# A change to a kernel

A Trainium2 kernel in raw Bass. Each change is traced through the code before it is run; then its result is given, and at the end why.

## The inputs

From the reference program:

~~~python
kernel_name = 'mk_xattn_seq_d1_seqx_r4_36b155'
~~~

The reference program's inputs, by name, type and shape:

~~~text
x: float32 [1, 2048, 256]
ctx_768: float32 [1, 1601, 192]
L0_xattn_Wq1: float32 [256, 1024]
L0_xattn_Wk1: float32 [256, 1024]
L0_xattn_Wv1: float32 [256, 1024]
L0_xattn_Wo1: float32 [1024, 256]
L0_xattn_bo1: float32 [256]
L0_xattn_Wq2: float32 [256, 1024]
L0_xattn_Wk2: float32 [192, 1024]
L0_xattn_Wv2: float32 [192, 1024]
L0_xattn_Wo2: float32 [1024, 256]
L0_xattn_bo2: float32 [256]
L0_xattn_Wp: float32 [256, 2048]
L0_xattn_bp: float32 [2048]
L0_xattn_Wf: float32 [1024, 256]
L0_xattn_bf: float32 [256]
L0_xattn_g1: float32 [256]
L0_xattn_b1: float32 [256]
L0_xattn_g2: float32 [256]
L0_xattn_b2: float32 [256]
L0_xattn_g3: float32 [256]
L0_xattn_b3: float32 [256]
~~~

## The kernel

This version passes the check below. Parts that the changes do not touch are left out, as marked.

~~~python
from contextlib import ExitStack
import concourse.bass as bass
from concourse import mybir
FP32 = mybir.dt.float32
FP32R = mybir.dt.float32r
ALU = mybir.AluOpType
ACT = mybir.ActivationFunctionType
AX = mybir.AxisListType
P = 128
HALF = P // 2
BANK = 512
TOKENS, DIM, CTX_TOKENS, CTX_DIM = 2048, 256, 1601, 192
HEADS, HEAD_DIM = 16, 64
# ... lines 14 to 17 left out
DIM_TILES = DIM // P
TOKEN_TILES = TOKENS // P
CHUNKS = TOKENS // BANK
PAIRS = HEADS // 2
UNITS = PAIRS * CHUNKS
PERIOD = 2 * CHUNKS
Q_TILES = BANK // P
MAX_TILES = 2 * Q_TILES * 4
# ... lines 26 to 28 left out
FF_TILES = FF // P
class Unit:
    def __init__(self, u, i=None):
        self.u, self.i = u, i
        self.chunk = u % CHUNKS
        self.parity = u % 2
        self.pair_parity = (u // CHUNKS) % 2
        self.first = u == 0 and i is None
        self.has_next = i is not None or u < UNITS - 1
        self.has_next_pair = i is not None or u < UNITS - CHUNKS
    def at(self, value, per_period):
        return value if self.i is None else self.i * per_period + value
def units(eng):
    yield Unit(0)
    loops = (UNITS - 1) // PERIOD
    with eng.Fori(0, loops) as i:
        for u in range(1, PERIOD + 1):
            yield Unit(u, i)
    for u in range(1 + loops * PERIOD, UNITS):
        yield Unit(u)
class Attention:
    def __init__(self, name, keys, key_chunks, max_chunks, key_rows, slots, max_steps, dve_adds):
        self.name, self.keys = name, keys
        self.steps = -(-keys // P)
        self.tile_keys = [min(P, keys - t * P) for t in range(self.steps)]
        self.key_chunks = key_chunks
# ... lines 55 to 58 left out
        each = -(-MAX_TILES // (hi - lo))
        self.max_at = {t: [] for t in range(self.steps)}
# ... lines 61 to 66 left out
        self.number, n = {}, 0
# ... lines 68 to 78 left out
        self.period_jobs = self.number[PERIOD + 1, "q"] - self.number[1, "q"]
        self.all_jobs = n
    def jobs_at(self, unit, t):
        names = []
        for slot, name in self.slots:
            if slot == t:
                if name in ("q", "row0", "row1") and not unit.has_next:
                    continue
                if name in ("kv0", "kv1"):
                    if not unit.has_next_pair:
                        continue
                    which = 2 * (unit.chunk % 2) + int(name[2])
                    name = ("k" if unit.chunk < 2 else "v") + str(which)
                if name in ("sum", "y0", "y1") and unit.first:
                    continue
                names.append(name)
        return names
    def job(self, unit, name):
        return unit.at(self.number[unit.u, name], self.period_jobs)
    def step(self, unit, t):
        return unit.at(unit.u * self.steps + t, PERIOD * self.steps)
    def adder(self, unit, t):
        back = 0 if t >= 0 else 1
        s = t + back * self.steps
        for kind, adds in (("dve", self.dve_adds), ("pool", self.pool_adds)):
            for n, group in enumerate(adds):
                if s in group:
                    return kind, unit.at((unit.u - back) * len(adds) + n + 1, PERIOD * len(adds))
def wait(eng, sem, value):
    if not isinstance(value, int) or value > 0:
        eng.wait_ge(sem, value)
def xattn_block(nc, x, ctx_768, Wq1, Wk1, Wv1, Wo1, bo1, Wq2, Wk2, Wv2, Wo2, bo2, Wp, bp, Wf, bf,
# ... lines 111 to 123 stand in the diff
    x_dram = x.rearrange("b (t p) d -> p (b t) d", p=P)
    out_dram = out.rearrange("b (t p) d -> p (b t) d", p=P)
    ctx_rows = ctx_768.rearrange("b t d -> (b t) d")
    wq_dram = [w.rearrange("(c p) n -> p c n", p=P) for w in (Wq1, Wq2)]
    wo_dram = [w.rearrange("(r p) n -> p r n", p=P) for w in (Wo1, Wo2)]
    ctx = ExitStack()
    with ctx:
        def sb(name, shape, dtype=FP32, stack=ctx):
            return stack.enter_context(nc.sbuf_tensor(name, shape, dtype))
        def sem(name):
            return ctx.enter_context(nc.semaphore(name))
        x_sb = sb("x_sb", [P, TOKEN_TILES, DIM])
        xn_t = sb("xn_t", [P, DIM_TILES, TOKENS])
        ctx_t = sb("ctx_t", [P, 2, CTX_TOKENS])
        q_hi = [[sb(f"q_hi{b}{a}", [P, BANK], FP32R) for a in range(2)] for b in range(2)]
        q_lo = [[sb(f"q_lo{b}{a}", [HALF + 1, BANK], FP32R) for a in range(2)] for b in range(2)]
        v_sb = sb("v_sb", [P, 2, TOKEN_TILES, P])
        probs = sb("probs", [P, RING, 2, BANK])
        pool_sum = sb("pool_sum", [P, 2, BANK])
        dve_sum = sb("dve_sum", [P, 2, 2, BANK])
        w_q = [[sb(f"w_q{l}{b}", [P, DIM_TILES, P]) for b in range(2)] for l in range(2)]
        w_k = [[sb(f"w_k{l}{b}", [P, DIM_TILES, P]) for b in range(2)] for l in range(2)]
        w_v = [[sb(f"w_v{l}{b}", [P, DIM_TILES, P]) for b in range(2)] for l in range(2)]
        w_o = [[sb(f"w_o{l}{b}", [P, DIM]) for b in range(2)] for l in range(2)]
        o_raw = sb("o_raw", [P, 2, BANK])
        o_norm = sb("o_norm", [P, BANK])
# ... lines 150 to 155 stand in the diff
        eps_col = sb("eps_col", [P, 1])
        gains = sb("gains", [P, 3, DIM_TILES])
        shifts = sb("shifts", [P, 3, DIM_TILES])
        bias_b = sb("bias_b", [P, 3, DIM])
        bp_sb = sb("bp_sb", [P, 2 * FF_TILES])
        stats = sb("stats", [P, TOKEN_TILES, 6])
        moments = sb("moments", [P, TOKEN_TILES, 2])
        std = sb("std", [P, TOKEN_TILES])
        rstd = sb("rstd", [P, TOKEN_TILES])
        attn_memory = ExitStack()
        k_hi_lo = [[sb(f"k_hi_lo{b}{a}", [P, TOKENS], FP32R, attn_memory) for a in range(2)] for b in range(2)]
        k_hi_one = [[sb(f"k_hi_one{b}{a}", [HALF + 1, TOKENS], FP32R, attn_memory) for a in range(2)]
                    for b in range(2)]
        attn_memory.close()
        w_p = sb("w_p", [P, DIM_TILES, 2 * FF])
        w_f = sb("w_f", [P, FF_TILES, DIM])
        gelu_sb = sb("gelu_sb", [P, 2, BANK])
        hidden = sb("hidden", [P, FF_TILES, BANK])
        xn_stage = probs[:, :, :, :].rearrange("p r a n -> p (r a n)").rearrange("p (t d) -> p t d", d=DIM)
        ctx_stage = v_sb[:, :, :, :].rearrange("p b t n -> p (b t n)")[:, 0:CTX_TILES * CTX_DIM].rearrange(
# ... lines 176 to 185 stand in the diff
        ff_loaded = sem("ff_loaded")
        qkv_loaded = [[sem(f"qkv_loaded{l}{b}") for b in range(2)] for l in range(2)]
        wo_loaded = [[sem(f"wo_loaded{l}{b}") for b in range(2)] for l in range(2)]
# ... lines 189 to 200 left out
        ctx_ready = sem("ctx_ready")
        bias_added = sem("bias_added")
        scores_ready = [sem(f"scores_ready{l}") for l in range(2)]
        probs_ready = [sem(f"probs_ready{l}") for l in range(2)]
        values_used = [sem(f"values_used{l}") for l in range(2)]
        max_tile_ready = [sem(f"max_tile_ready{l}") for l in range(2)]
        max_tile_taken = [sem(f"max_tile_taken{l}") for l in range(2)]
# ... lines 208 to 213 stand in the diff
        sums_merged = [sem(f"sums_merged{l}") for l in range(2)]
        out_copied = [sem(f"out_copied{l}") for l in range(2)]
        out_normed = [sem(f"out_normed{l}") for l in range(2)]
# ... lines 217 to 221 left out
        result_ready = sem("result_ready")
        out_stored = sem("out_stored")
        QKV_DMAS = [3, 5]
# ... lines 225 to 230 stand in the diff
            def load_qkv(l, b, cols):
                s = qkv_loaded[l][b]
                sp.dma_start(w_q[l][b][:, :, :], wq_dram[l][:, :, cols]).then_inc(s, 16)
                for w, dram in ((w_k, (Wk1, Wk2)[l]), (w_v, (Wv1, Wv2)[l])):
                    if l == 0:
                        sp.dma_start(w[l][b][:, :, :],
                                     dram.rearrange("(c p) n -> p c n", p=P)[:, :, cols]).then_inc(s, 16)
                    else:
                        for c, rows in enumerate(cross_attn.key_rows):
                            sp.dma_start(w[l][b][0:rows, c, :], dram[c * P:c * P + rows, cols]).then_inc(s, 16)
            for g in range(4):
                sp.dma_start(x_sb[:, 4 * g:4 * g + 4, :], x_dram[:, 4 * g:4 * g + 4, :]).then_inc(x_loaded[g], 16)
            for n, (g, b) in enumerate(((g1, b1), (g2, b2), (g3, b3))):
                sp.dma_start(gains[:, n, :], g.rearrange("(c p) -> p c", p=P), allow_slow_non_contiguous=True).then_inc(vec_loaded, 16)
                sp.dma_start(shifts[:, n, :], b.rearrange("(c p) -> p c", p=P), allow_slow_non_contiguous=True).then_inc(vec_loaded, 16)
            for n, b in enumerate((bo1, bo2, bf)):
                sp.dma_start(bias_b[:, n, :], b.partition_broadcast(P)).then_inc(vec_loaded, 16)
            sp.dma_start(bp_sb[:, :], bp.rearrange("(f p) -> p f", p=P), allow_slow_non_contiguous=True).then_inc(vec_loaded, 16)
            load_qkv(0, 0, slice(0, P))
            full = (CTX_TILES - 1) * P
            sp.dma_start(ctx_stage[:, 0:CTX_TILES - 1, :],
                         ctx_rows[0:full, :].rearrange("(t p) d -> p t d", p=P)).then_inc(ctx_loaded, 16)
            sp.dma_start(ctx_stage[0:CTX_LAST, CTX_TILES - 1, :], ctx_rows[full:CTX_TOKENS, :]).then_inc(ctx_loaded, 16)
            load_qkv(0, 1, slice(P, 2 * P))
            for l in range(2):
                for b in range(2):
# ... lines 257 to 273 stand in the diff
            with sp.Fori(0, CHUNKS) as q:
                sp.wait_ge(result_ready, q * 2 + 2)
                sp.dma_start(out_dram[:, bass.ds(q * 4, 4), :], x_sb[:, bass.ds(q * 4, 4), :]).then_inc(out_stored, 16)
            sp.wait_ge(out_stored, 16 * CHUNKS)
        @block.gpsimd
        def _(pool):
            nc.gpsimd.memset(ident[:, :], 0.0).then_inc(ident_zeroed, 1)
            pool.wait_ge(ident_zeroed, 1)
            nc.gpsimd.affine_select(out=ident[:, :], in_=ident[:, :], compare_op=ALU.not_equal, fill=1.0,
# ... lines 283 to 290 left out
            def attention(l, A):
                for unit in units(pool):
                    for n, group in enumerate(A.pool_adds):
                        s = group[-1]
                        rows = A.tile_keys[s]
                        slots = [(unit.u * A.steps + t) % RING for t in group]
                        if n == 0 and not unit.first:
                            pool.wait_ge(sums_merged[l], unit.at(unit.u, PERIOD))
                        if n > 0:
                            pool.wait_ge(pool_added[l], unit.at(unit.u * len(A.pool_adds) + n,
                                                                PERIOD * len(A.pool_adds)))
                        pool.wait_ge(probs_ready[l], unit.at(2 * (unit.u * A.steps + s) + 2, 2 * PERIOD * A.steps))
                        first = probs[0:rows, slots[0], :, :] if n == 0 else pool_sum[0:rows, :, :]
                        nc.gpsimd.tensor_tensor(pool_sum[0:rows, :, :], first, probs[0:rows, slots[-1], :, :],
                                                ALU.add).then_inc(pool_added[l], 1)
            add_bias(0)
            attention(0, self_attn)
            add_bias(1)
            attention(1, cross_attn)
            add_bias(2)
        @block.tensor
        def _(pe):
            def layer_norm(n):
                if n == 0:
                    pe.wait_ge(ident_ready, 1)
                for g in range(4):
                    for c in range(DIM_TILES):
                        k = 2 * g + c
# ... lines 319 to 325 stand in the diff
                pe.wait_ge(ctx_loaded, 32)
                for g in range(4):
                    for c, rows in enumerate(cross_attn.key_rows):
                        k = 2 * g + c
                        pe.wait_ge(xn_ready, 8)
                        wait(pe, ctx_ready, k - 3)
# ... lines 332 to 338 stand in the diff
                src = xn_t if l == 0 else ctx_t
                def scores(unit, t):
                    m = A.tile_keys[t]
# ... lines 342 to 357 stand in the diff
                    pe.wait_ge(probs_ready[l], unit.at(2 * (unit.u * A.steps + t) + 2, 2 * PERIOD * A.steps))
                    if t == 0 and not unit.first:
                        pe.wait_ge(out_copied[l], unit.at(unit.u, PERIOD))
                    for a in range(2):
                        last = nc.tensor.matmul(out_bank[a * HALF:(a + 1) * HALF, :],
                                                v_sb[0:m, unit.pair_parity, t, a * HALF:(a + 1) * HALF],
                                                probs[0:m, slot, a, :], start=(t == 0), stop=(t == A.steps - 1))
                    last.then_inc(values_used[l], 1)
                def max_tile(unit, n):
# ... lines 367 to 382 stand in the diff
                        chunk = nxt % CHUNKS
                        for c in range(DIM_TILES):
                            last = nc.tensor.matmul(work[:, :], w_q[l][(nxt // CHUNKS) % 2][:, c, :],
                                                    xn_t[:, c, chunk * BANK:(chunk + 1) * BANK],
                                                    start=(c == 0), stop=(c == DIM_TILES - 1))
                    elif name[0] == "k":
                        if name == "k0":
                            pe.wait_ge(qkv_loaded[l][pair % 2],
                                       unit.at(16 * QKV_DMAS[l] * (pair // 2 + 1), 16 * QKV_DMAS[l]))
                        start, width = A.key_chunks[int(name[1])]
                        for c, rows in enumerate(A.key_rows):
                            last = nc.tensor.matmul(work[:, 0:width], w_k[l][pair % 2][0:rows, c, :],
                                                    src[0:rows, c, start:start + width],
                                                    start=(c == 0), stop=(c == DIM_TILES - 1))
                    elif name[0] == "v":
                        for t in range(4 * int(name[1]), min(4 * int(name[1]) + 4, A.steps)):
                            m = A.tile_keys[t]
                            for c, rows in enumerate(A.key_rows):
                                last = nc.tensor.matmul(work[0:m, (t % 4) * P:(t % 4 + 1) * P],
# ... lines 402 to 404 left out
                    elif name == "sum":
                        pe.wait_ge(sums_merged[l], unit.at(unit.u, PERIOD))
                        prev = (unit.u - 1) % 2
                        for a in range(2):
                            last = nc.tensor.matmul(work[a * HALF:(a + 1) * HALF, :], ones[:, 0:HALF],
                                                    dve_sum[:, prev, a, :], start=True, stop=True)
                    elif name[0] == "y":
                        prev_pair = (unit.u - 1) // CHUNKS
                        if name == "y0":
                            pe.wait_ge(out_normed[l], unit.at(unit.u, PERIOD))
                            if (unit.u - 1) % CHUNKS == 0:
                                pe.wait_ge(wo_loaded[l][prev_pair % 2], unit.at(16 * (prev_pair // 2 + 1), 16))
                        for k in range(2):
                            i = 2 * int(name[1]) + k
                            last = nc.tensor.matmul(work[:, k * DIM:(k + 1) * DIM], o_norm[:, i * P:(i + 1) * P],
                                                    w_o[l][prev_pair % 2][:, :], start=True, stop=True)
# ... lines 421 to 429 stand in the diff
                if l == 0:
                    pe.wait_ge(ctx_ready, 8)
                    pe.wait_ge(key_ones, 4)
                pe.wait_ge(consts_set, 1)
                for name in ("k0", "k1", "k2", "k3", "q", "v0", "v1", "v2", "v3"):
                    job(before, name)
                for n in range(MAX_TILES):
                    max_tile(before, n)
                job(before, "row0")
# ... lines 439 to 454 stand in the diff
                    job(after, name)
            layer_norm(0)
            turn_context()
            attention(0, self_attn)
            layer_norm(1)
            attention(1, cross_attn)
            layer_norm(2)
            pe.wait_ge(xn_ready, 24)
# ... lines 463 to 469 stand in the diff
                            last = nc.tensor.matmul(dst[:, :], w_p[:, c, col:col + P],
                                                    xn_t[:, c, bass.ds(q * BANK, BANK)],
                                                    start=(c == 0), stop=(c == DIM_TILES - 1))
                        last.then_inc(s, 1)
                for j in range(2):
                    wait(pe, result_ready, q * 2 + (j - 1))
                    pe.wait_ge(hidden_done, q * FF_TILES + FF_TILES)
                    for k in range(2):
                        i = 2 * j + k
                        for f in range(FF_TILES):
                            last = nc.tensor.matmul(max_banks[j][:, k * DIM:(k + 1) * DIM],
                                                    hidden[:, f, i * P:(i + 1) * P], w_f[:, f, :],
                                                    start=(f == 0), stop=(f == FF_TILES - 1))
                    last.then_inc(down_ready, 1)
            feed_forward(0)
            with pe.Fori(1, CHUNKS) as q:
                feed_forward(q)
        @block.scalar
        def _(act):
            def layer_norm(n):
# ... lines 490 to 494 left out
                if n == 0:
                    act.wait_ge(vec_loaded, 160)
                for g in range(4):
# ... lines 498 to 504 stand in the diff
                for g in range(4):
                    for c, rows in enumerate(cross_attn.key_rows):
                        k = 2 * g + c
# ... lines 508 to 514 stand in the diff
                    slot = (unit.u * A.steps + t) % RING
                    for a in range(2):
                        act.wait_ge(scores_ready[l], unit.at(2 * (unit.u * A.steps + t) + a + 1,
                                                             2 * PERIOD * A.steps))
                        if a == 0 and not (unit.first and t < RING):
# ... lines 520 to 546 stand in the diff
                        tiles = min(4, A.steps - t0)
                        m = A.tile_keys[t0]
                        nc.scalar.copy(v_sb[0:m, pair_parity, t0:t0 + tiles, :],
# ... lines 550 to 557 stand in the diff
                for unit in units(act):
                    for t in range(A.steps):
# ... lines 560 to 565 stand in the diff
            for b in range(2):
                for a in range(2):
                    for n in range(TOKENS // BANK):
                        last = nc.scalar.copy(k_hi_one[b][a][HALF:HALF + 1, n * BANK:(n + 1) * BANK], one_row[:, :])
                    last.then_inc(key_ones, 1)
            attention(0, self_attn)
            layer_norm(1)
            attention(1, cross_attn)
            layer_norm(2)
            def gelu(q):
# ... lines 576 to 582 stand in the diff
                gelu(q)
        @block.vector
        def _(dve):
# ... lines 586 to 588 left out
            def layer_norm(n):
                if n > 0:
                    dve.wait_ge(work_taken[n - 1], layers[n - 1].all_jobs)
# ... lines 592 to 599 left out
                for g in range(4):
                    dve.wait_ge(std_done, 4 * n + g + 1)
                    nc.vector.reciprocal(rstd[:, 4 * g:4 * g + 4], std[:, 4 * g:4 * g + 4]).then_inc(rstd_done, 1)
# ... lines 603 to 606 left out
            def attention(l, A):
                def take_max(unit, n):
                    nxt = unit.u + 1
# ... lines 610 to 616 stand in the diff
                        heads = slice(a * Q_TILES, (a + 1) * Q_TILES)
                        nc.vector.tensor_reduce(query_max[:, heads], part_max[:, heads, :], AX.X,
                                                ALU.max).then_inc(head_max_ready[l], 1)
                def add_probs(unit, n):
                    group = A.dve_adds[n]
                    s = group[-1]
                    rows = A.tile_keys[s]
                    slots = [(unit.u * A.steps + t) % RING for t in group]
                    sums = dve_sum[0:rows, unit.parity, :, :]
                    dve.wait_ge(probs_ready[l], unit.at(2 * (unit.u * A.steps + s) + 2, 2 * PERIOD * A.steps))
                    if n > 0:
                        dve.wait_ge(dve_added[l], unit.at(unit.u * len(A.dve_adds) + n, PERIOD * len(A.dve_adds)))
# ... lines 629 to 637 stand in the diff
                    dve.wait_ge(dve_added[l], unit.at(unit.u * len(A.dve_adds), PERIOD * len(A.dve_adds)))
# ... lines 639 to 644 stand in the diff
                        for a in range(2):
                            if name == "q":
                                hi = q_hi[nxt % 2][a][0:HALF, :]
                                lo, width = q_lo[nxt % 2][a][0:HALF, :], BANK
                            else:
                                start, width = A.key_chunks[int(name[1])]
                                both = k_hi_lo[pair_parity][a]
                                hi, lo = both[0:HALF, start:start + width], both[HALF:P, start:start + width]
                            last = nc.vector.tensor_tensor(lo, work[a * HALF:(a + 1) * HALF, 0:width],
                                                           hi.bitcast(FP32), ALU.subtract)
# ... lines 655 to 661 stand in the diff
                                                ALU.mult).then_inc(out_normed[l], 1)
                    elif name[0] == "y":
                        t = 4 * ((unit.u - 1) % CHUNKS) + 2 * int(name[1])
                        rows = x_sb[:, t:t + 2, :]
# ... lines 666 to 697 stand in the diff
            attention(1, cross_attn)
            layer_norm(2)
            def feed_forward(q):
                for f in range(FF_TILES):
# ... lines 702 to 708 stand in the diff
                    dve.wait_ge(down_ready, q * 2 + (j + 1))
                    rows = x_sb[:, bass.ds(q * 4 + 2 * j, 2), :]
                    nc.vector.tensor_tensor(rows, rows, max_banks[j][:, :].rearrange("p (t d) -> p t d", d=DIM),
# ... lines 712 to 714 left out
            with dve.Fori(1, CHUNKS) as q:
# ... lines 716 to 735 left out
~~~

## The check

Each version is built for the chip and then run in the instruction-level simulator with its race detector on. The run must end, and the outputs must be finite and agree with the reference within bounds. A version can fail by a data race, a semaphore race, a deadlock, NaN or inf, wrong values, a read of memory that it has not written, or a refusal by the build. The simulator fills memory that was never written with NaN and refuses most reads of bytes that still belong to an earlier tile.

## Change 1, to the kernel above

~~~diff
--- before.py
+++ after.py
@@ -111,13 +111,13 @@
                 g1, b1, g2, b2, g3, b3, out):
     self_attn = Attention(
         "self", TOKENS, [(BANK * j, BANK) for j in range(4)], [(BANK * j, BANK) for j in range(4)], [P, P],
-        [(0, "q"), (2, "kv0"), (4, "sum"), (6, "y0"), (7, "y1"), (9, "kv1"), (10, "row0"), (15, "row1")],
+        [(0, "q"), (2, "kv0"), (4, "sum"), (7, "y0"), (8, "y1"), (10, "kv1"), (12, "row0"), (14, "row1")],
         (3, 14), [(0, 1), (6,), (11,)])
     width = -(-CTX_TOKENS // 8) * 2
     cross_attn = Attention(
         "cross", CTX_TOKENS, [(BANK * j, min(BANK, CTX_TOKENS - BANK * j)) for j in range(4)],
         [(min(j * (width - 2), CTX_TOKENS - width), width) for j in range(4)], [P, CTX_DIM - P],
-        [(0, "q"), (2, "kv0"), (4, "sum"), (6, "y0"), (7, "y1"), (8, "kv1"), (9, "row0"), (12, "row1")],
+        [(0, "q"), (2, "kv0"), (4, "sum"), (7, "y0"), (8, "y1"), (9, "kv1"), (10, "row0"), (11, "row1")],
         (3, 11), [(0, 1), (5,), (9,)])
     assert cross_attn.max_chunks[-1][0] + width == CTX_TOKENS
     layers = [self_attn, cross_attn]
@@ -150,6 +150,7 @@
         sum_recip = sb("sum_recip", [P, BANK])
         part_max = sb("part_max", [P, 2 * Q_TILES, 4])
         query_max = sb("query_max", [P, 2 * Q_TILES])
+        max_rows = [sb(f"max_rows{a}", [Q_TILES, P], FP32R) for a in range(2)]
         ident = sb("ident", [P, P])
         ones = sb("ones", [P, P])
         one_row = sb("one_row", [1, BANK])
@@ -176,10 +177,11 @@
             "p (t d) -> p t d", d=CTX_DIM)
         def bank(name):
             return ctx.enter_context(nc.psum_tensor(name, [P, BANK], FP32))
-        score_banks = [bank(f"scores{n}") for n in range(4)]
-        max_banks = [bank(f"max_scores{n}") for n in range(2)]
+        score_banks = [bank(f"scores{n}") for n in range(2)]
+        max_banks = [bank(f"max_scores{n}") for n in range(4)]
         out_bank = bank("attn_out")
-        work = bank("work")
+        work_bank = bank("work")
+        four_banks = [work_bank, out_bank] + score_banks
         x_loaded = [sem(f"x_loaded{g}") for g in range(4)]
         ctx_loaded = sem("ctx_loaded")
         vec_loaded = sem("vec_loaded")
@@ -208,6 +210,9 @@
         head_max_ready = [sem(f"head_max_ready{l}") for l in range(2)]
         work_ready = [sem(f"work_ready{l}") for l in range(2)]
         work_taken = [sem(f"work_taken{l}") for l in range(2)]
+        queries_doubled = [sem(f"queries_doubled{l}") for l in range(2)]
+        keys_doubled = [sem(f"keys_doubled{l}") for l in range(2)]
+        rows_placed = [[sem(f"rows_placed{l}{a}") for a in range(2)] for l in range(2)]
         hi_ready = [sem(f"hi_ready{l}") for l in range(2)]
         pool_added = [sem(f"pool_added{l}") for l in range(2)]
         dve_added = [sem(f"dve_added{l}") for l in range(2)]
@@ -225,6 +230,8 @@
         SPLITS = PERIOD + 8
         def split_number(A, unit_u, name):
             return sum(1 for (u, n), k in A.number.items() if n[0] in "qk" and k < A.number[unit_u, name])
+        def job_bank(A, unit, name):
+            return four_banks[A.number[-1, name] % 4] if unit.u < 0 else work_bank
         block = ctx.enter_context(nc.Block())
         @block.sync
         def _(sp):
@@ -257,17 +264,44 @@
                     sp.dma_start(w_o[l][b][:, :], wo_dram[l][:, b, :]).then_inc(wo_loaded[l][b], 16)
             for b in range(2):
                 load_qkv(1, b, slice(b * P, b * P + P))
+            def attention(l, A):
+                def job(unit, name):
+                    nxt = unit.u + 1
+                    if name == "q":
+                        sp.wait_ge(hi_ready[l], unit.at(split_number(A, unit.u, name) + 1, SPLITS))
+                        for a in range(2):
+                            q = q_hi[nxt % 2][a]
+                            sp.dma_start(q[HALF:P, :].bitcast(FP32), q[0:HALF, :].bitcast(FP32)).then_inc(queries_doubled[l], 16)
+                    elif name[0] == "k":
+                        sp.wait_ge(hi_ready[l], unit.at(split_number(A, unit.u, name) + 1, SPLITS))
+                        start, width = A.key_chunks[int(name[1])]
+                        b = (unit.u // CHUNKS + 1) % 2
+                        for a in range(2):
+                            sp.dma_start(k_hi_one[b][a][0:HALF, start:start + width].bitcast(FP32),
+                                         k_hi_lo[b][a][0:HALF, start:start + width].bitcast(FP32)).then_inc(keys_doubled[l], 16)
+                    elif name[:3] == "row":
+                        a = int(name[3])
+                        sp.wait_ge(work_taken[l], A.job(unit, name) + 1)
+                        sp.dma_start(q_lo[nxt % 2][a][HALF:HALF + 1, :].bitcast(FP32).rearrange("p (i n) -> p i n", n=P),
+                                     max_rows[a][:, :].bitcast(FP32).unsqueeze(0)).then_inc(rows_placed[l][a], 16)
+                before = Unit(-1)
+                for name in ("k0", "k1", "k2", "k3", "q", "row0", "row1"):
+                    job(before, name)
+                for unit in units(sp):
+                    for t in range(A.steps):
+                        for name in A.jobs_at(unit, t):
+                            job(unit, name)
+                            if name == "q" and unit.chunk == 2 and unit.u // CHUNKS + 2 < PAIRS:
+                                sp.wait_ge(work_ready[l], A.job(unit, "q") + 1)
+                                b = unit.pair_parity
+                                load_qkv(l, b, bass.ds(unit.at((unit.u // CHUNKS + 2) * P, 2 * P), P))
+                            if name == "y1" and unit.chunk == 0 and unit.u >= CHUNKS and unit.has_next_pair:
+                                sp.wait_ge(work_ready[l], A.job(unit, "y1") + 1)
+                                pair = unit.u // CHUNKS + 1
+                                sp.dma_start(w_o[l][pair % 2][:, :], wo_dram[l][:, bass.ds(unit.at(pair, 2), 1), :]
+                                             .rearrange("p r n -> p (r n)")).then_inc(wo_loaded[l][pair % 2], 16)
             for l, A in enumerate(layers):
-                with sp.Fori(0, (PAIRS - 2) // 2) as i:
-                    for k in range(2):
-                        used = Unit(CHUNKS * k + 2, i)
-                        sp.wait_ge(work_ready[l], A.job(used, "q") + 1)
-                        col = i * (2 * P) + (2 + k) * P
-                        load_qkv(l, k, bass.ds(col, P))
-                        used = Unit(CHUNKS * (k + 1), i)
-                        sp.wait_ge(work_ready[l], A.job(used, "y1") + 1)
-                        sp.dma_start(w_o[l][k][:, :], wo_dram[l][:, bass.ds(i * 2 + (2 + k), 1), :].rearrange(
-                            "p r n -> p (r n)")).then_inc(wo_loaded[l][k], 16)
+                attention(l, A)
             sp.wait_ge(scores_ready[1], 2 * UNITS * cross_attn.steps)
             sp.dma_start(w_p[:, :, :], Wp.rearrange("(c p) n -> p c n", p=P)).then_inc(ff_loaded, 16)
             sp.dma_start(w_f[:, :, :], Wf.rearrange("(f p) n -> p f n", p=P)).then_inc(ff_loaded, 16)
@@ -319,7 +353,7 @@
                         wait(pe, xn_ready, 8 * n + k - 3 if k > 3 else 0)
                         for j in range(4):
                             pe.wait_ge(normalised, TOKEN_TILES * n + 4 * g + j + 1)
-                            last = nc.tensor.transpose(score_banks[k % 4][:, j * P:(j + 1) * P],
+                            last = nc.tensor.transpose(four_banks[k % 4][:, j * P:(j + 1) * P],
                                                        xn_stage[:, 4 * g + j, c * P:(c + 1) * P], ident[:, :])
                         last.then_inc(xn_turned, 1)
             def turn_context():
@@ -332,7 +366,7 @@
                         for t in range(4 * g, min(4 * g + 4, CTX_TILES)):
                             m = cross_attn.tile_keys[t]
                             last = nc.tensor.transpose(
-                                score_banks[k % 4][0:rows, (t - 4 * g) * P:(t - 4 * g) * P + m],
+                                four_banks[k % 4][0:rows, (t - 4 * g) * P:(t - 4 * g) * P + m],
                                 ctx_stage[0:m, t, c * P:c * P + rows], ident[0:m, 0:m])
                         last.then_inc(ctx_turned, 1)
             def attention(l, A):
@@ -342,16 +376,18 @@
                     cols = slice(t * P, t * P + m)
                     for a in range(2):
                         k_both, k_one = k_hi_lo[unit.pair_parity][a], k_hi_one[unit.pair_parity][a]
-                        dst = score_banks[2 * ((unit.u * A.steps + t) % 2) + a][0:m, :]
-                        if not (unit.first and t < 2):
-                            pe.wait_ge(probs_ready[l], unit.at(2 * (unit.u * A.steps + t - 2) + a + 1,
+                        dst = score_banks[a][0:m, :]
+                        if not (unit.first and t == 0):
+                            pe.wait_ge(probs_ready[l], unit.at(2 * (unit.u * A.steps + t - 1) + a + 1,
                                                                2 * PERIOD * A.steps))
+                        nc.tensor.matmul(dst, k_both[:, cols], q_hi[unit.parity][a][:, :], start=True, stop=False)
                         if t == 0:
-                            before = unit.u - 1
-                            pe.wait_ge(work_taken[l], unit.at(A.number[before, f"row{a}"] + 1, A.period_jobs))
-                        nc.tensor.matmul(dst, k_both[:, cols], q_hi[unit.parity][a][:, :], start=True, stop=False)
+                            pe.wait_ge(rows_placed[l][a], unit.at(16 * (unit.u + 1), 16 * PERIOD))
+                            if unit.chunk == 0 and a == 0:
+                                pe.wait_ge(keys_doubled[l], unit.at(128 * (unit.u // CHUNKS + 1), 256))
                         nc.tensor.matmul(dst, k_one[:, cols], q_lo[unit.parity][a][:, :],
                                          start=False, stop=True).then_inc(scores_ready[l], 1)
+                        yield
                 def weighted_values(unit, t):
                     m = A.tile_keys[t]
                     slot = (unit.u * A.steps + t) % RING
@@ -367,16 +403,19 @@
                     nxt = unit.u + 1
                     a, i, kc = n // 16, n // 4 % 4, n % 4
                     start, width = A.max_chunks[kc]
-                    dst = max_banks[n % 2][:, 0:width]
-                    if not (unit.u == -1 and n < 2):
-                        pe.wait_ge(max_tile_taken[l], unit.at(MAX_TILES * nxt + n - 1, PERIOD * MAX_TILES))
+                    dst = max_banks[n % 4][:, 0:width]
+                    if not (unit.u == -1 and n < 4):
+                        pe.wait_ge(max_tile_taken[l], unit.at(MAX_TILES * nxt + n - 3, PERIOD * MAX_TILES))
                     if n == 0:
                         pe.wait_ge(work_taken[l], A.job(unit, "q") + 1)
+                        pe.wait_ge(queries_doubled[l], unit.at(32 * (nxt + 1), 32 * PERIOD))
                     nc.tensor.matmul(dst, q_hi[nxt % 2][a][:, i * P:(i + 1) * P],
                                      k_hi_lo[(nxt // CHUNKS) % 2][a][:, start:start + width],
                                      start=True, stop=True).then_inc(max_tile_ready[l], 1)
                 def job(unit, name):
-                    wait(pe, work_taken[l], A.job(unit, name))
+                    n = A.job(unit, name)
+                    work = job_bank(A, unit, name)
+                    wait(pe, work_taken[l], n - 3 if unit.u < 0 else n)
                     nxt = unit.u + 1
                     pair = (unit.u // CHUNKS + 1)
                     if name == "q":
@@ -421,9 +460,8 @@
                     else:
                         a = int(name[3])
                         pe.wait_ge(head_max_ready[l], unit.at(2 * nxt + a + 1, 2 * PERIOD))
-                        for i in range(Q_TILES):
-                            j = a * Q_TILES + i
-                            last = nc.tensor.transpose(work[0:1, i * P:(i + 1) * P], query_max[:, j:j + 1], ident[:, :])
+                        last = nc.tensor.transpose(work[0:Q_TILES, 0:P],
+                                                   query_max[:, a * Q_TILES:(a + 1) * Q_TILES], ident[:, :])
                     last.then_inc(work_ready[l], 1)
                 before = Unit(-1)
                 pe.wait_ge(xn_ready, 8 * (l + 1))
@@ -439,16 +477,18 @@
                 job(before, "row1")
                 for unit in units(pe):
                     for t in range(A.steps):
-                        scores(unit, t)
-                        if unit.has_next:
-                            for n in A.max_at[t]:
-                                max_tile(unit, n)
+                        tiles = list(A.max_at[t]) if unit.has_next else []
+                        for _ in scores(unit, t):
+                            if tiles:
+                                max_tile(unit, tiles.pop(0))
                         for name in A.jobs_at(unit, t):
                             job(unit, name)
                         if t > 0:
                             weighted_values(unit, t - 1)
                         elif not unit.first:
                             weighted_values(Unit(unit.u - 1, unit.i), A.steps - 1)
+                        for n in tiles:
+                            max_tile(unit, n)
                 weighted_values(unit, A.steps - 1)
                 after = Unit(UNITS)
                 for name in ("sum", "y0", "y1"):
@@ -463,7 +503,7 @@
             pe.wait_ge(ff_loaded, 32)
             def feed_forward(q):
                 for f in range(FF_TILES):
-                    gate, up = score_banks[2 * (f % 2)], score_banks[2 * (f % 2) + 1]
+                    gate, up = four_banks[2 * (f % 2)], four_banks[2 * (f % 2) + 1]
                     wait(pe, hidden_done, q * FF_TILES + (f - 1))
                     for dst, col, s in ((gate, FF + f * P, gate_ready), (up, f * P, up_ready)):
                         for c in range(DIM_TILES):
@@ -498,7 +538,7 @@
                     for c in range(DIM_TILES):
                         k = 2 * g + c
                         act.wait_ge(xn_turned, 8 * n + k + 1)
-                        nc.scalar.activation(xn_t[:, c, g * BANK:(g + 1) * BANK], score_banks[k % 4][:, :],
+                        nc.scalar.activation(xn_t[:, c, g * BANK:(g + 1) * BANK], four_banks[k % 4][:, :],
                                              ACT.Identity, bias=shifts[:, n, c:c + 1],
                                              scale=gains[:, n, c:c + 1]).then_inc(xn_ready, 1)
             def take_context():
@@ -508,7 +548,7 @@
                         width = min(BANK, CTX_TOKENS - g * BANK)
                         act.wait_ge(ctx_turned, k + 1)
                         nc.scalar.copy(ctx_t[0:rows, c, g * BANK:g * BANK + width],
-                                       score_banks[k % 4][0:rows, 0:width]).then_inc(ctx_ready, 1)
+                                       four_banks[k % 4][0:rows, 0:width]).then_inc(ctx_ready, 1)
             def attention(l, A):
                 def exp(unit, t):
                     m = A.tile_keys[t]
@@ -520,27 +560,26 @@
                             act.wait_ge(values_used[l], unit.at(unit.u * A.steps + t - RING + 1, PERIOD * A.steps))
                             kind, adds = A.adder(unit, t - RING)
                             act.wait_ge({"dve": dve_added, "pool": pool_added}[kind][l], adds)
-                        src = score_banks[2 * ((unit.u * A.steps + t) % 2) + a][0:m, :]
+                        src = score_banks[a][0:m, :]
                         nc.scalar.activation(probs[0:m, slot, a, :], src, ACT.Exp,
                                              scale=SCALE).then_inc(probs_ready[l], 1)
                 def job(unit, name):
                     if name[0] not in "qkvr":
                         return
                     act.wait_ge(work_ready[l], A.job(unit, name) + 1)
+                    work = job_bank(A, unit, name)
                     nxt = unit.u + 1
                     pair_parity = (unit.u // CHUNKS + 1) % 2
                     if name == "q":
                         for a in range(2):
                             src = work[a * HALF:(a + 1) * HALF, :]
-                            nc.scalar.copy(q_hi[nxt % 2][a][0:HALF, :], src)
-                            last = nc.scalar.copy(q_hi[nxt % 2][a][HALF:P, :], src)
+                            last = nc.scalar.copy(q_hi[nxt % 2][a][0:HALF, :], src)
                         last.then_inc(hi_ready[l], 1)
                     elif name[0] == "k":
                         start, width = A.key_chunks[int(name[1])]
                         for a in range(2):
                             src = work[a * HALF:(a + 1) * HALF, 0:width]
-                            nc.scalar.copy(k_hi_lo[pair_parity][a][0:HALF, start:start + width], src)
-                            last = nc.scalar.copy(k_hi_one[pair_parity][a][0:HALF, start:start + width], src)
+                            last = nc.scalar.copy(k_hi_lo[pair_parity][a][0:HALF, start:start + width], src)
                         last.then_inc(hi_ready[l], 1)
                     elif name[0] == "v":
                         t0 = 4 * int(name[1])
@@ -550,8 +589,11 @@
                                        work[0:m, 0:tiles * P].rearrange("p (t n) -> p t n", n=P)
                                        ).then_inc(work_taken[l], 1)
                     else:
-                        nc.scalar.mul(q_lo[nxt % 2][int(name[3])][HALF:HALF + 1, :], work[0:1, :],
+                        nc.scalar.mul(max_rows[int(name[3])][:, :], work[0:Q_TILES, 0:P],
                                       -1.0).then_inc(work_taken[l], 1)
+                def copy_out(unit):
+                    act.wait_ge(values_used[l], unit.at(unit.u * A.steps, PERIOD * A.steps))
+                    nc.scalar.copy(o_raw[:, (unit.u - 1) % 2, :], out_bank[:, :]).then_inc(out_copied[l], 1)
                 before = Unit(-1)
                 for name in ("k0", "k1", "k2", "k3", "q", "v0", "v1", "v2", "v3", "row0", "row1"):
                     job(before, name)
@@ -560,6 +602,9 @@
                         exp(unit, t)
                         for name in A.jobs_at(unit, t):
                             job(unit, name)
+                        if t == 0 and not unit.first:
+                            copy_out(unit)
+                copy_out(Unit(UNITS))
             layer_norm(0)
             take_context()
             act.wait_ge(consts_set, 1)
@@ -576,7 +621,7 @@
                 for f in range(FF_TILES):
                     wait(act, gate_ready, q * FF_TILES + (f + 1))
                     wait(act, hidden_done, q * FF_TILES + (f - 1))
-                    nc.scalar.activation(gelu_sb[:, f % 2, :], score_banks[2 * (f % 2)][:, :], ACT.Gelu,
+                    nc.scalar.activation(gelu_sb[:, f % 2, :], four_banks[2 * (f % 2)][:, :], ACT.Gelu,
                                          bias=bp_sb[:, FF_TILES + f:FF_TILES + f + 1]).then_inc(gelu_done, 1)
             gelu(0)
             with act.Fori(1, CHUNKS) as q:
@@ -610,7 +655,7 @@
                     a, j, kc = n // 16, n // 4, n % 4
                     width = A.max_chunks[kc][1]
                     dve.wait_ge(max_tile_ready[l], unit.at(MAX_TILES * nxt + n + 1, PERIOD * MAX_TILES))
-                    nc.vector.tensor_reduce(part_max[:, j, kc:kc + 1], max_banks[n % 2][:, 0:width], AX.X,
+                    nc.vector.tensor_reduce(part_max[:, j, kc:kc + 1], max_banks[n % 4][:, 0:width], AX.X,
                                             ALU.max).then_inc(max_tile_taken[l], 1)
                     if n % 16 == 15:
                         dve.wait_ge(max_tile_taken[l], unit.at(MAX_TILES * nxt + n + 1, PERIOD * MAX_TILES))
@@ -629,9 +674,6 @@
                     first = probs[0:rows, slots[0], :, :] if n == 0 else sums
                     nc.vector.tensor_tensor(sums, first, probs[0:rows, slots[-1], :, :],
                                             ALU.add).then_inc(dve_added[l], 1)
-                def copy_out(unit):
-                    dve.wait_ge(values_used[l], unit.at(unit.u * A.steps, PERIOD * A.steps))
-                    nc.vector.tensor_copy(o_raw[:, (unit.u - 1) % 2, :], out_bank[:, :]).then_inc(out_copied[l], 1)
                 def merge_sums(unit):
                     sums = dve_sum[:, (unit.u - 1) % 2, :, :]
                     dve.wait_ge(pool_added[l], unit.at(unit.u * len(A.pool_adds), PERIOD * len(A.pool_adds)))
@@ -639,6 +681,7 @@
                     nc.vector.tensor_tensor(sums, sums, pool_sum[:, :, :], ALU.add).then_inc(sums_merged[l], 1)
                 def job(unit, name):
                     nxt = unit.u + 1
+                    work = job_bank(A, unit, name)
                     if name[0] in "qk":
                         pair_parity = (unit.u // CHUNKS + 1) % 2
                         dve.wait_ge(hi_ready[l], unit.at(split_number(A, unit.u, name) + 1, SPLITS))
@@ -655,7 +698,12 @@
                         last.then_inc(work_taken[l], 1)
                     elif name == "sum":
                         dve.wait_ge(work_ready[l], A.job(unit, name) + 1)
-                        nc.vector.reciprocal(sum_recip[:, :], work[:, :]).then_inc(work_taken[l], 1)
+                        for part in range(4):
+                            cols = slice(part * P, (part + 1) * P)
+                            last = nc.vector.reciprocal(sum_recip[:, cols], work[:, cols])
+                            if part < 3:
+                                yield
+                        last.then_inc(work_taken[l], 1)
                         dve.wait_ge(work_taken[l], A.job(unit, name) + 1)
                         dve.wait_ge(out_copied[l], unit.at(unit.u, PERIOD))
                         nc.vector.tensor_tensor(o_norm[:, :], o_raw[:, (unit.u - 1) % 2, :], sum_recip[:, :],
@@ -666,32 +714,36 @@
                         dve.wait_ge(work_ready[l], A.job(unit, name) + 1)
                         nc.vector.tensor_tensor(rows, rows, work[:, :].rearrange("p (t d) -> p t d", d=DIM),
                                                 ALU.add).then_inc(work_taken[l], 1)
+                def jobs(unit, t):
+                    for name in A.jobs_at(unit, t):
+                        yield from job(unit, name)
+                def finish(parts):
+                    for _ in parts:
+                        pass
                 before = Unit(-1)
                 for name in ("k0", "k1", "k2", "k3", "q"):
-                    job(before, name)
+                    finish(job(before, name))
                 for n in range(MAX_TILES):
                     take_max(before, n)
                 for unit in units(dve):
                     if unit.u == 0:
                         dve.wait_ge(bias_added, 4 * l + 4)
                     for t in range(A.steps):
-                        if t == 0 and not unit.first:
-                            copy_out(unit)
-                        if unit.has_next:
-                            for n in A.max_at[t]:
-                                take_max(unit, n)
+                        tiles = list(A.max_at[t]) if unit.has_next else []
                         if t == 3 and not unit.first:
                             merge_sums(unit)
-                        for name in A.jobs_at(unit, t):
-                            job(unit, name)
+                        for _ in jobs(unit, t):
+                            if tiles:
+                                take_max(unit, tiles.pop(0))
+                        for n in tiles:
+                            take_max(unit, n)
                         for n, group in enumerate(A.dve_adds):
                             if group[-1] == t - 1:
                                 add_probs(unit, n)
                 after = Unit(UNITS)
-                copy_out(after)
                 merge_sums(after)
                 for name in ("sum", "y0", "y1"):
-                    job(after, name)
+                    finish(job(after, name))
             layer_norm(0)
             attention(0, self_attn)
             layer_norm(1)
@@ -702,7 +754,7 @@
                     dve.wait_ge(up_ready, q * FF_TILES + (f + 1))
                     dve.wait_ge(gelu_done, q * FF_TILES + (f + 1))
                     wait(dve, down_ready, q * 2)
-                    nc.vector.scalar_tensor_tensor(hidden[:, f, :], score_banks[2 * (f % 2) + 1][:, :],
+                    nc.vector.scalar_tensor_tensor(hidden[:, f, :], four_banks[2 * (f % 2) + 1][:, :],
                                                    bp_sb[:, f:f + 1], gelu_sb[:, f % 2, :], ALU.add,
                                                    ALU.mult).then_inc(hidden_done, 1)
                 for j in range(2):
~~~

### Trace

1. The hunks, in order.
 - Constants: job slots of both layers move (y0, y1, kv1, row0, row1).
 - SBUF: `max_rows`, two [4, 128] FP32R tiles, 1 KiB per partition together.
 - PSUM: score banks 4 to 2, max banks 2 to 4. `four_banks = [work_bank, out_bank] + score_banks`.
 - Semaphores: `queries_doubled`, `keys_doubled`, `rows_placed`.
 - `job_bank`: prologue jobs rotate through `four_banks`, later ones use `work_bank`.
 - SP: a new `attention` doubles q_hi and k rows by DMA, places rows, and takes over weight loads.
 - PE: transposes go to `four_banks`. Scores use one bank per head and are a generator. Max tiles rotate over four banks, and prologue jobs wait `n - 3`. The row transpose is [4, 128].
 - ACT: drops the second copies, writes `max_rows`, takes over `copy_out`.
 - DVE: `job` becomes a generator, the reciprocal is in four parts, `copy_out` is gone.
 - Feed forward: `four_banks` instead of `score_banks`.

2. PSUM: 2 + 4 + 1 + 1 = 8 banks of 2 KiB, which is the full 16 KiB. SBUF grows by about 1 KiB per partition; `RING` and `FF` are left out, so the total cannot be formed. ACT writes `max_rows` from partitions 0 to 3 of PSUM, which is legal. The [4, 128] transpose takes `query_max[:, 4a:4a+4]` with 128 input partitions and `ident`, which is consistent.

3. SP weight loads. At chunk 2, u=2 and 6 in the loop with i=0..2 load pairs 2,3 up to 6,7. The tail u=26 gives 6+2=8, not below 8. w_o: u=4 loads pair 2 and u=8 pair 3, reaching 7 at i=2; u=28 has no next pair. Six loads of each kind remain, as before. Each load waits on `work_ready` of the last user, so this closes.

4. Are the doubled rows counted? A q job makes 2 DMAs, 32 per unit, and `32 * (nxt + 1)` is the total through nxt. Keys: 4 jobs × 2 × 16 = 128 per pair, and `128 * (pair + 1)` with 256 per period fits. Rows: 16 per unit per head. Each wait asks for the whole total issued so far, because the next DMAs depend on later PE work; these close. The first score matmul reads the doubled q_hi half; `queries_doubled` was waited for by max tile 0 of that unit. `k_one` is read only after `keys_doubled`.

5. Row DMA: source `max_rows[a][:, :]...unsqueeze(0)` has shape [1, 4, 128], where dim 1 steps whole partitions. The Trainium skill's page "DMA: Bandwidth & Descriptors" warns that such a pattern builds but mis-addresses, since the partition comes from dim 0 only. Whether the size-1 leading dim is folded away before lowering is not shown. This stays a possible fault of the real chip, with its effect on the check open.

6. Prologue jobs. PE's order is k0, k1, k2, k3, q, v0, v1, v2, v3, then row0, row1. The numbering lines are left out, but the passing version waited `work_taken >= n` in this order, so the numbers are 0 to 10. Banks by n%4: k0 work, k1 out, k2 s0, k3 s1, q work, v0 out, v1 s0, v2 s1, v3 work, row0 out, row1 s0.

7. Who increments `work_taken`? For k and q it is DVE: `last.then_inc(work_taken[l], 1)` after `dve.wait_ge(hi_ready...)`. For v it is ACT: `nc.scalar.copy(v_sb...).then_inc(work_taken[l], 1)`. Before the change, PE wrote job n only when all n earlier jobs were taken, so at most one increment was outstanding and its author was fixed.

8. Now the wait is `wait(pe, work_taken[l], n - 3 if unit.u < 0 else n)`. The values are: q waits 1, v0 waits 2, v1 waits 3, v2 waits 4, v3 waits 5. Does anything make ACT's v0 increment follow DVE's k2, k3 and q increments? ACT's `job` waits only on `work_ready`. After k3 and q it copies and increments `hi_ready`, waiting on nothing from DVE. PE's v0 needs `work_taken >= 2`, that is k0 and k1 only. So ACT can post v0 while DVE has not yet posted k2, k3 or q.

9. v1 therefore waits for 3, which can be met by k0, k1, k2 or by k0, k1, v0. In the second case v1 overwrites s0, which DVE's k2 subtraction is still reading. For v2, 4 can be k0, k1, k2, v0 with k3 still read from s1. For v3, 5 can be k0..k3 and v0 while DVE still reads q from `work_bank`. The last is likely in time too: DVE's q pass starts only after ACT's q copies and makes two PSUM subtractions, while ACT's v0 is one copy.

10. Does another wait cover it? `hi_ready` is posted by ACT and read by DVE, the wrong direction. The max tile wait `A.job(unit, "q") + 1` = 5 comes after the v jobs and can also be met with v increments, before DVE has written the low key halves. `queries_doubled` follows ACT's copy only. Nothing closes it.

11. Rows: row0 needs `head_max_ready`, posted by DVE after its k and q jobs, so DVE is finished by then, and ACT does v0..v3, row0 in order. SP's wait of 10 is sound. The first `weighted_values` into `out_bank` and first scores into s0, s1 come after `rows_placed` or `probs_ready`. The first score matmul into s0, however, is issued before `rows_placed`; for `unit.first` at t=0 there is no `probs_ready` wait. For a=0 nothing printed before that matmul waits for ACT's read of row1 in s0 (number 10), since PE's own row1 job only posts `work_ready`.

12. So scores(unit 0, t=0, a=0) writes s0 with `start=True` while ACT's `nc.scalar.mul(max_rows[1]...)` may still read it. That is a second fault, a data race on bank and bytes, later in the program. In steady state rows use `work_bank`, so it occurs only in the prologue.

13. `copy_out` on ACT comes at t=0 after `exp` and the q job. PE posts q's `work_ready` before `weighted_values` of the previous unit's last step, and the PE wait before the next overwrite is `out_copied` at t=1. Up to that point PE needs nothing from ACT that comes after `copy_out`, so no cycle appears. The DVE normalisation waits `out_copied`, and the pool and DVE sums are unchanged.

14. Weighing: the first fault met is the shared `work_taken` in the layer 0 prologue. Two engines increment it with no order between them, and PE's waits of 3, 4 and 5 accept either. The resulting bank overwrites (v over k2, k3 or q, and scores over row1) are data races depending on time, or may be reported instead. The forecast is a semaphore race, with a data race as the next most likely report.

Verdict before the run: it fails with a semaphore race (chance of passing: 7 in 100).

### Result

The version was refused by the build.

~~~text
ValueError: I-104: neuron-cc cannot compile the DMA traced at kernel.py:285. Its source access pattern on max_rows0 is [[1, 1], [32, 16], [1, 32]] ([step, count] in elements, after Bass reshaped it to match the other side), starting at element 0. Dim 0 has a step of 1, but dim 0 on SB visits partitions, which are 128 elements apart in this tensor. To stay inside one partition, make that partition dim 0 with a count of 1 and put the steps in later dims, for example tile[p : p + 1, :].rearrange("o (a b) -> o a b", b=...). To visit several partitions, step a multiple of 128 elements, or issue one DMA for each step of dim 0.
  line 786, in kernel: r = _run(nc, [arrays], core_ids=[0])
~~~

## Trying a fix

Step 5 found it: kernel.py:285 is the row DMA, whose `unsqueeze(0)` leaves `max_rows0`'s four partitions outside dim 0; the message prints it reshaped, with step 1 instead of 128. One DMA per source row cures it; each adds 16, so `rows_placed` must count 64.

~~~diff
--- before.py
+++ after.py
@@ -283,6 +283,7 @@
                         a = int(name[3])
                         sp.wait_ge(work_taken[l], A.job(unit, name) + 1)
-                        sp.dma_start(q_lo[nxt % 2][a][HALF:HALF + 1, :].bitcast(FP32).rearrange("p (i n) -> p i n", n=P),
-                                     max_rows[a][:, :].bitcast(FP32).unsqueeze(0)).then_inc(rows_placed[l][a], 16)
+                        for i in range(Q_TILES):
+                            sp.dma_start(q_lo[nxt % 2][a][HALF:HALF + 1, i * P:(i + 1) * P].bitcast(FP32),
+                                         max_rows[a][i:i + 1, :].bitcast(FP32)).then_inc(rows_placed[l][a], 16)
                 before = Unit(-1)
                 for name in ("k0", "k1", "k2", "k3", "q", "row0", "row1"):
@@ -383,5 +384,5 @@
                         nc.tensor.matmul(dst, k_both[:, cols], q_hi[unit.parity][a][:, :], start=True, stop=False)
                         if t == 0:
-                            pe.wait_ge(rows_placed[l][a], unit.at(16 * (unit.u + 1), 16 * PERIOD))
+                            pe.wait_ge(rows_placed[l][a], unit.at(16 * Q_TILES * (unit.u + 1), 16 * Q_TILES * PERIOD))
                             if unit.chunk == 0 and a == 0:
                                 pe.wait_ge(keys_doubled[l], unit.at(128 * (unit.u // CHUNKS + 1), 256))
~~~

Each DMA now reads 128 elements of one partition and writes 128 of one partition, so the refusal should go. Four increments of 16 give 64 per unit and head, 2048 over 32 units, matching the new wait. The faults of steps 8 and 12 were hidden by the refusal and remain: ACT's v increments are unordered against DVE's k and q increments on `work_taken`, and row1 shares a score bank. A semaphore race is therefore the likely report. Chance of passing: 8 in 100.

The patched version failed with a semaphore race.

~~~text
SemaphoreRace: Activation (I-12299) increments semaphore 143:work_taken0 from 5 to 6 and is not ordered after PE (I-2593)'s wait for it >= 3, which can be met by DVE (I-17635) (incremented it to 3) and also by this update: on hardware the wait may pass after either.
~~~

### A second try, on top of the first

The run shows the first fault gone; another that it hid now shows. PE's wait for `work_taken0` >= 3 comes from `n - 3` with v1 as job 6. It means k0, k1 and k2, taken by DVE. But v0 waits only for 2, and ACT then posts v0's increment without waiting for DVE; here it moved 5 to 6, but it could be the third. The change's line `n - 3 if unit.u < 0 else n` set this off. Prologue v jobs must wait for all five DVE increments, hence at least q's number plus one; this also guards max tile 0's wait for 5. The same bank rotation lets the first score matmul overwrite row1 (job 10, bank `score_banks[0]`) while ACT reads it, so PE must also wait for row1's take.

~~~diff
--- before.py
+++ after.py
@@ -417,5 +417,8 @@
                     n = A.job(unit, name)
                     work = job_bank(A, unit, name)
-                    wait(pe, work_taken[l], n - 3 if unit.u < 0 else n)
+                    if unit.u < 0:
+                        wait(pe, work_taken[l], max(n - 3, A.job(unit, "q") + 1) if name[0] == "v" else n - 3)
+                    else:
+                        wait(pe, work_taken[l], n)
                     nxt = unit.u + 1
                     pair = (unit.u // CHUNKS + 1)
@@ -477,4 +480,5 @@
                 job(before, "row0")
                 job(before, "row1")
+                pe.wait_ge(work_taken[l], A.job(before, "row1") + 1)
                 for unit in units(pe):
                     for t in range(A.steps):
~~~

v0 to v3 now wait for 5, which only DVE's k and q increments can supply, so every ACT increment follows that wait. Rows wait for 6 and 7, after v0 and v1, and ACT posts in order. The wait for 11 orders row1's read before the scores. None of these takes depends on later PE work, so no cycle is added. What remains is a fault in code the run had not judged, or in the many left-out lines. Chance of passing: 74 in 100.

The patched version passed the check.

The run confirms that the patched version builds, ends and agrees with the reference; it was not run on a chip. The two patches together cure both reported faults. The second makes v0, v1 and v2 wait for more than the reuse of their banks needs: they had waited for 2, 3 and 4. Separate counts for ACT and DVE might be another mend, but no run tested them. The job numbers, "row1 (job 10" among them, rest on left-out lines, and no run tested row1's wait alone.

## Why change 1 failed

The rule that decides the refusal comes from the message: on the SBUF side dim 0 visits partitions. The DMA page of the Trainium skill agrees that the partition is taken from dim 0 only, but it says that such a pattern builds and that neuron-cc rejects only the plain transposed form; here the build refused it. Before the change no DMA was involved: ACT wrote the row of `q_lo` straight from `work[0:1, :]`.

The second fault has its own rule. An increment that a wait for at least a count did not count is safe when it is ordered after the wait, or after the increments that the wait counted. For v1's wait for 3, ACT's increment for v0 was ordered after neither. Before the change `wait(pe, work_taken[l], A.job(unit, name))` took in every earlier job, so each later increment followed the wait.

On a chip. The build refuses this version, so no program exists and nothing reaches a chip.

The trace in hindsight. Step 5 found the deciding line and the rule, then left them as "a possible fault of the real chip" because folding of the size-1 dim was not shown. Folding could not be relied on: the source pattern in the message begins with `[1, 1]`, so the size-1 dim stayed as dim 0 and the four partitions of the source were left to later dims. Step 14 dropped the point from the ranking and was false in calling the shared `work_taken` "the first fault met": a build refusal comes before any race.

Steps 8 to 10 were right about the next fault: once the refusal was gone, the run reported the semaphore race that they describe. The overwrite of row1 in step 12 was never reported by itself; the patched version closes it with the wait after `job(before, "row1")`.

Step 2 judged the legality of `max_rows` for ACT only, and not for the DMA that reads it.

To carry over. When a change adds a DMA that gathers several SBUF partitions into one, check that dim 0 of each SBUF-side pattern is the partition dim; an `unsqueeze(0)` in front of a multi-partition slice moves it away, and one DMA for each row avoids it. When a wait on a count that two engines share is loosened, check that an increment by either engine cannot stand in for the other's.
